# A change to a kernel

A Trainium2 kernel in raw Bass. Each change is traced through the code before it is run; then its result is given, and at the end why.

## The inputs

From the reference program:

~~~python
kernel_name = 'mk_prb_d1_jaxref_r4_f0e1e1'
~~~

The reference program's inputs, by name, type and shape:

~~~text
L0_attn_query: float32 [2, 2048, 256]
L0_attn_Wq: float32 [256, 256]
L0_attn_bq: float32 [256]
L0_attn_Wk: float32 [256, 256]
L0_attn_bk: float32 [256]
L0_attn_Wv: float32 [256, 256]
L0_attn_bv: float32 [256]
L0_attn_Wo: float32 [256, 256]
L0_attn_bo: float32 [256]
L0_attn_gq: float32 [256]
L0_attn_betaq: float32 [256]
L0_attn_gk: float32 [256]
L0_attn_betak: float32 [256]
L0_attn_gv: float32 [256]
L0_attn_betav: float32 [256]
L0_attn_go: float32 [256]
L0_attn_betao: float32 [256]
L0_attn_scale: float32 []
L0_ffn_router_w: float32 [8, 256]
L0_ffn_up_proj: float32 [8, 256, 512]
L0_ffn_down_proj: float32 [8, 256, 256]
~~~

## The kernel

This version passes the check below. Parts that the changes do not touch are left out, as marked.

~~~python
from contextlib import ExitStack
import numpy as np
import concourse.bass as bass
from concourse import mybir
F32 = mybir.dt.float32
F32R = mybir.dt.float32r
BF16 = mybir.dt.bfloat16
FP16 = mybir.dt.float16
I32 = mybir.dt.int32
ALU = mybir.AluOpType
ACT = mybir.ActivationFunctionType
AXX = mybir.AxisListType.X
P = 128
B, N, D = 2, 2048, 256
HEAD = 16
E, F = 8, 256
NT = B * N // P
NB = N // P
KC = D // P
G3, G4 = 3, 4
TOPK = 2
SLOT_TILES = (B * N * TOPK + E * (P - 1)) // P
QUADS = (SLOT_TILES - 1) // 4
SLOTS = SLOT_TILES * P
PADS = SLOTS - B * N * TOPK
PC = PADS // P
# ... lines 27 to 33 stand in the diff
PW = 2 * F
EPS = 1e-5
BIG = 1.0e38
BELOW_ALL = -3.0e38
OFFSETS = [0, 1, -1, 2, -2, 4, -4, 8, -8]
WARM = 16
POOL_PIECES, PIECE_STEP = 8, 5
LOOP = 12
LGT_PIECE, BIAS_PIECE, PAD_PIECE, XT_PIECE = 9, 13, 15, 17
XT_TILES = NT - RG
PAD_TILE = 3
LAG = 3
# ... lines 46 to 56 stand in the diff
        def sem(name):
            return ctx.enter_context(nc.semaphore(name))
        slot_x = nc.dram_tensor("slot_x", (SLOTS, ROW), F32, kind="Internal").ap()
        slot_y = nc.dram_tensor("slot_y", (Y_ROWS, D), F32, kind="Internal").ap()
        vec_d = nc.dram_tensor("vec_d", (2, G4 * D), F32, kind="Internal").ap()
        x_pairs = x.rearrange("b (a p) d -> p a b d", p=P)
# ... lines 63 to 71 left out
        def place_in(start):
            at = [start]
            def put(name, shape, dt=F32):
                t = nc.alloc_sbuf_tensor_at(name, shape, dt, offset=at[0])
                at[0] += int(np.prod(shape[1:])) * size[dt]
                at[0] += (-at[0]) % 64
                ends[start] = max(ends.get(start, 0), at[0])
                assert at[0] <= base + 4 * room, (name, at[0] - base - 4 * room)
                return t
            return put
        keep = place_in(base)
        thr_r = keep("thr_r", [P, G4 * D])
        bias_r = keep("bias_r", [P, G4 * D], F32R)
        wo_h = keep("wo_h", [P, KC, D], F32R)
        wo_l = keep("wo_l", [P, KC, D], F32R)
        scale_c = keep("scale_c", [P, 1])
        id_f = keep("id_f", [P, P])
        id_b = keep("id_b", [P, P], BF16)
        ones_r = keep("ones_r", [P, P], F32R)
        half_s = keep("half_s", [P, P], BF16)
        pick_s = keep("pick_s", [P, far_pick.shape[1]], BF16)
        mask_s = keep("mask_s", [P, P], BF16)
        neg_half = keep("neg_half", [P, NT])
        gates = keep("gates", [P, TOPK, NT])
        gwork = keep("gwork", [P, 3, NT])
        pos = keep("pos", [P, TOPK, NT], I32)
        owner_f = keep("owner_f", [P, SLOT_TILES])
        owner = keep("owner", [P, SLOT_TILES], I32)
        pad_i = keep("pad_i", [P, PC], I32)
        eps_c = keep("eps_c", [P, 1])
# ... lines 102 to 113 stand in the diff
        lgT = place_in(r_w + LGT_PIECE * 2 * PW * 4)("lgT", [E, NT * P])
        put = place_in(r_w + BIAS_PIECE * 2 * PW * 4)
        bias_f = put("bias_f", [2, G4 * D])
        bias_h = put("bias_h", [2, G4 * D], F32R)
        put = place_in(r_w + PAD_PIECE * 2 * PW * 4)
        pad_rows = put("pad_rows", [P, PC, ROW])
        w_rt = put("w_rt", [P, KC, E])
# ... lines 121 to 127 stand in the diff
        w_f = put("w_f", [P, KC, G4 * D])
        sgn_r = put("sgn_r", [P, G4 * D])
        xst = put("xst", [P, NT, 6])
        xsum, xdif, xm2, xmean, xvar, xrstd = (put(n, [P, NT]) for n in ("xsum", "xdif", "xm2", "xmean", "xvar", "xrstd"))
# ... lines 132 to 140 left out
        qT = place_in(r_q)("qT", [P, NT, KC * P], BF16)
        xT_q = place_in(r_q + XT_TILES * D * 2)("xT_q", [P, RG // 2, KC, P])
        put = place_in(r_q)
# ... lines 144 to 156 left out
        put = place_in(r_a)
# ... lines 158 to 161 left out
        ex = place_in(r_e)("ex", [P, 4, ROW])
        assert ends[r_e] >= ends[r_a]
        put = place_in(r_a)
# ... lines 165 to 168 left out
        ey = put("ey", [P, 4, D])
        put = place_in(r_a)
        o_spk = put("o_spk", [P, 2, B * D], BF16)
        oT = put("oT", [P, 2, B * KC, P], F32R)
        r_b = ends[r_e]
        put = place_in(r_b)
# ... lines 175 to 177 left out
        before_s = put("before_s", [P, P], BF16)
        ones_b = put("ones_b", [P, P], BF16)
        put = place_in(r_b)
# ... lines 181 to 187 stand in the diff
        x_ps = [banks[i] for i in range(4)]
        lgT_ps = [banks[4], banks[5]]
        lg_ps = banks[7]
        rank_ps = banks[7]
# ... lines 192 to 214 stand in the diff
        piece_in = [sem(f"piece_in{i}") for i in range(2)]
        ex_in = [sem(f"ex_in{i}") for i in range(4)]
        y_out = [sem(f"y_out{i}") for i in range(4)]
        y_in = [sem(f"y_in{c}") for c in range(YCH)]
        def num(i):
            return isinstance(i, int)
        def early(t, n):
            return num(t) and t < n
        def cut(ap2, start, width):
            return ap2[:, start:start + width] if num(start) else ap2[:, bass.ds(start, width)]
# ... lines 225 to 257 left out
        def loop(eng, n, unroll, body, peel):
            for t in range(peel):
                body(t, t)
            with eng.Fori(0, (n - peel) // unroll) as i:
                for u in range(unroll):
                    body(i * unroll + (peel + u), peel + u)
# ... lines 264 to 267 left out
        def _(sp):
            for c, (lo, hi) in enumerate(X_CHUNKS):
                for b in range(B):
                    sp.dma_start(xn[:, lo + b:hi:B, 0:D], x_pairs[:, lo // B:hi // B, b, :]).then_inc(x_in[c], 16)
            sp.wait_ge(s["two_set"], 1)
            sp.dma_start(vec_d.rearrange("i (p j) -> p i j", p=P), two_col[:, :, :]).then_inc(s["two_out"], 16)
            sp.wait_ge(s["two_out"], 16)
            sp.dma_start(thr_r[:, :], vec_d[0].partition_broadcast(P)).then_inc(s["two_back"], 16)
            sp.dma_start(sgn_r[:, :], vec_d[1].partition_broadcast(P)).then_inc(s["two_back"], 16)
            def load_piece(n, u):
                if not early(n, 2):
                    sp.wait_ge(s["pool_piece"], n - 1)
                sp.dma_start(ew_f[:, u, :], entry(pieces, n)).then_inc(piece_in[u], 16)
# ... lines 281 to 293 stand in the diff
                load_tile(j, j % 4)
# ... lines 295 to 305 stand in the diff
                sp.dma_start(xres[:, a * B:(a + 1) * B, :], x_pairs[:, a, :, :]).then_inc(s["xres_in"], 16)
            sp.wait_ge(s["up_done"], SLOT_TILES)
            sp.wait_ge(s["down_done"], SLOT_TILES)
            for r in range(4):
                sp.wait_ge(y_out[r], 16 * len(range(r, SLOT_TILES, 4)))
            for c in range(YCH):
                k = slice(c * NB // YCH, (c + 1) * NB // YCH)
                for b in range(B):
                    sp.dma_start(y_tok[:, k, b, :, :].rearrange("p a k d -> p a (k d)"), y_pairs[:, k, b, :]).then_inc(y_in[c], 16)
            for a in range(NB):
                if a < LATE:
                    sp.wait_ge(s["fin_done"], a + 1)
                else:
                    sp.wait_ge(s["late_done"], a - LATE + 1)
# ... lines 320 to 322 left out
        def _(act):
# ... lines 324 to 396 left out
            def keep_qT(t, m):
                act.wait_ge(s["q_turned"], t + 1)
                nc.scalar.activation(entry(qT, t), q_ps, ACT.Copy, bias=-1.0, scale=2.0).then_inc(s["qT_set"], 1)
# ... lines 400 to 407 left out
            def deviations(t, m):
                r = m // 2 % 2
                act.wait_ge(s["ssq_done"], G3 * (t + 1))
                nc.scalar.activation(std[:, r, :], ssq[:, r, :], ACT.Sqrt, scale=1.0 / D, bias=eps_c[:, 0:1]).then_inc(s["std_done"], 1)
# ... lines 412 to 434 left out
            def gate_act(j, m):
                act.wait_ge(s["up_done"], j + 1)
                if not early(j, 2):
                    act.wait_ge(s["hid_done"], j - 1)
                nc.scalar.activation(gact[:, m % 2, :], h_ps[m % 2][:, 0:F], ACT.Silu).then_inc(s["gact_done"], 1)
            def keep_exh(j, m):
                act.wait_ge(s["ex_turned"], j + 1)
                nc.scalar.activation(flat2(exT_h[:, m % 2, :, :]), ex_ps[m % 2], ACT.Copy).then_inc(s["exh_set"], 1)
            def keep_hidh(j, m):
                act.wait_ge(s["hid_turned"], j + 1)
                nc.scalar.activation(flat2(hidT_h[:, m % 2, :, :]), hT_ps[m % 2], ACT.Copy).then_inc(s["hidh_set"], 1)
            def keep_y(j, m, stored):
                act.wait_ge(s["down_done"], j + 1)
                if not early(j, 4):
                    act.wait_ge(y_out[m % 4], 16 * stored)
                nc.scalar.activation(ey[:, m % 4, :], y_ps[m % 2], ACT.Copy).then_inc(s["ey_done"], 1)
            def expert(j, m, i):
                gate_act(j, m)
                if not (num(j) and j >= SLOT_TILES - 2):
                    keep_exh(j + 2, m + 2)
                if not early(j, 1):
# ... lines 456 to 487 stand in the diff
                if a == 0:
                    act.wait_ge(s["ssq_done"], G3 * NT)
                else:
# ... lines 491 to 497 stand in the diff
                    act.wait_ge(y_in[a // (NB // YCH)], 16 * B)
# ... lines 499 to 510 stand in the diff
        @block.gpsimd
        def _(pool):
            g = nc.gpsimd
            order = [0]
            def step(ins):
                order[0] += 1
                ins.then_inc(s["pool_order"], 1)
            def settled():
                pool.wait_ge(s["pool_order"], order[0])
# ... lines 520 to 535 left out
            def piece_lower(n, m):
                pool.wait_ge(s["piece_h"], n + 1)
                g.tensor_tensor(piece(n, 1), ew_f[:, m % 2, :], piece(n, 0).bitcast(F32), ALU.subtract).then_inc(s["pool_piece"], 1)
# ... lines 539 to 542 left out
            for n in range(1, POOL_PIECES):
                if n == 4:
                    pool.wait_ge(s["w_halved"], 2 * KC)
                    g.tensor_tensor(wo_l[:, :, :], w_f[:, :, G3 * D:], wo_h[:, :, :].bitcast(F32), ALU.subtract).then_inc(s["wo_parted"], 1)
                piece_lower(n, n)
            pool.wait_ge(s["placed"], 1)
            for t in range(NT):
                if t + LEAD <= NT:
# ... lines 551 to 557 stand in the diff
                if t >= PAD_TILE:
# ... lines 559 to 573 stand in the diff
                    pool.wait_ge(s["w_spk"], B * (a - 1))
# ... lines 575 to 593 stand in the diff
        @block.vector
        def _(dve):
            v = nc.vector
            order = [0]
            def step(ins):
                order[0] += 1
                return ins.then_inc(s["dve_order"], 1)
            def settled():
                dve.wait_ge(s["dve_order"], order[0])
# ... lines 603 to 706 left out
            v.tensor_tensor(gwork[:, 0, :], best[:, 2, :], best[:, 0, :], ALU.subtract).then_inc(s["gap_set"], 1)
# ... lines 708 to 760 left out
                v.tensor_copy(pad_i[:, :], pad_f[:, :]).then_inc(s["pads_placed"], 1)
            def keep_exl(j, m):
                dve.wait_ge(s["exh_set"], j + 1)
                v.tensor_tensor(flat2(exT_l[:, m % 2, :, :]), ex_ps[m % 2], flat2(exT_h[:, m % 2, :, :]).bitcast(F32),
                                ALU.subtract).then_inc(s["exl_set"], 1)
# ... lines 766 to 768 left out
                v.tensor_tensor(piece(n, 1), ew_f[:, m % 2, :], piece(n, 0).bitcast(F32), ALU.subtract).then_inc(s["piece_l"], 1)
# ... lines 770 to 815 left out
            def hidden(j, m):
                dve.wait_ge(s["gact_done"], j + 1)
                v.tensor_tensor(hid[:, m % 2, :], gact[:, m % 2, :], h_ps[m % 2][:, F:2 * F], ALU.mult).then_inc(s["hid_done"], 1)
            def keep_hidl(j, m):
# ... lines 820 to 872 stand in the diff
                    v.scalar_tensor_tensor(y_tok[:, a, b, 0, :], y_tok[:, a, b, 0, :], gates[:, 0, a * B + b:a * B + b + 1],
                                           y_tok[:, a, b, 1, :], ALU.mult, ALU.add).then_inc(s["moe_added"], 1)
            def out_variance(a):
                dve.wait_ge(s["w_ssq"], B * (a + 1))
                v.tensor_scalar(veps[:, a % 2, 0:B], ssq[:, a % 2, 0:B], 1.0 / D, EPS, ALU.mult, ALU.add).then_inc(s["w_var"], 1)
# ... lines 878 to 901 stand in the diff
        @block.tensor
        def _(pe):
            mm = nc.tensor.matmul
            turn = nc.tensor.transpose
            def three(dst, a_h, a_l, b_h, b_l, first, last):
                mm(dst, a_h, b_h, start=first, stop=False)
                mm(dst, a_h, b_l, start=False, stop=False)
                return mm(dst, a_l, b_h, start=False, stop=last)
# ... lines 910 to 913 left out
            def turn_pair(i):
                if i >= 4:
                    pe.wait_ge(s["xT_ready"], i - 3)
                for r in range(2):
                    t = 2 * i + r
                    pe.wait_ge(s["xn_done"], t + 1)
                    for c in range(KC):
                        last = turn(x_ps[i % 4][:, (r * KC + c) * P:(r * KC + c + 1) * P], xn[:, t, c * P:(c + 1) * P], id_f[:, :])
                last.then_inc(s["x_turned"], 1)
            def logits(g):
# ... lines 924 to 927 left out
                for t in range(0, RG, n):
                    where, at = xT_part(g * RG + t)
                    for c in range(KC):
                        last = mm(lgT_ps[g % 2][0:E, t * P:(t + n) * P].rearrange("e (t k) -> e t k", k=P), w_rt[:, c, :],
# ... lines 932 to 953 left out
            def turn_q(t, m):
                pe.wait_ge(s["spk_done"], G3 * (t + 1))
                if not early(t, 1):
                    pe.wait_ge(s["qT_set"], t)
                for c in range(KC):
                    last = turn(q_ps[:, c * P:(c + 1) * P], qk_spk[:, m % 4, 0, c * P:(c + 1) * P], id_b[:, :])
                last.then_inc(s["q_turned"], 1)
            def project(t, m):
                r = m // 2 % 2
                pe.wait_ge(s["xl_set"], t + 1)
                if not early(t, 4):
                    pe.wait_ge(s["spk_done"], G3 * (t - 4) + 4 if m % 2 == 0 else G3 * (t - 4) + 3)
                for i in range(m % 2 * G3, (m % 2 + 1) * G3):
                    g = PAIR[i][1]
                    cols = slice(g * D, (g + 1) * D)
                    mm(proj_ps[r][i], ones_r[:, :], bias_r[:, cols], start=True, stop=False)
                    for c in range(KC):
                        last = three(proj_ps[r][i], xT_h[:, m % 2, c, :], xT_l[:, m % 2, c, :], w_h[:, c, cols], w_l[:, c, cols],
                                     False, c == KC - 1)
                    last.then_inc(s["proj_done"], 1)
            def sum_kv(t, m):
# ... lines 975 to 981 stand in the diff
                for c in range(B * KC):
                    mm(kv_ps[:, c * P:(c + 1) * P], far_v[:, 0:P], id_b[:, :], start=(c == 0), stop=False, skip_group_check=True)
            def project_and_sum(t, m, i):
# ... lines 985 to 987 left out
                if not early(t, 4):
# ... lines 989 to 999 left out
            def experts_of(j, n):
                _, es = nc.values_load_multi_w_load_instructions(
                    cut(owner[0:1, :], j, n), engines=[mybir.EngineType.PE], min_val=0, max_val=E - 1,
                    skip_runtime_bounds_check_because="a count of at most E - 1 experts' ends")
                return [ew[:, bass.ds(e * EP, EP), :, :] for e in es]
            def turn_ex(j, m, loaded):
                u = m % 4
                pe.wait_ge(ex_in[u], 16 * loaded)
                for c in range(KC):
                    last = turn(ex_ps[m % 2][:, c * P:(c + 1) * P], ex[:, u, c * P:(c + 1) * P], id_f[:, :])
                last.then_inc(s["ex_turned"], 1)
            def up_proj(j, m, w):
                u = m % 2
                pe.wait_ge(s["exl_set"], j + 1)
                for c in range(KC):
                    last = three(h_ps[u][:, :], exT_h[:, u, c, :], exT_l[:, u, c, :], w[:, c, 0, :], w[:, c, 1, :], c == 0, c == KC - 1)
                last.then_inc(s["up_done"], 1)
            def turn_hid(j, m):
                u = m % 2
                pe.wait_ge(s["hid_done"], j + 1)
                for c in range(KC):
                    last = turn(hT_ps[u][:, c * P:(c + 1) * P], hid[:, u, c * P:(c + 1) * P], id_f[:, :])
                last.then_inc(s["hid_turned"], 1)
            def down_proj(j, m, w):
# ... lines 1024 to 1031 stand in the diff
                                 w[:, KC, 1, c * D:(c + 1) * D], c == 0, c == KC - 1)
                last.then_inc(s["down_done"], 1)
            def expert(j, m, i, w, w_down):
                up_proj(j, m, w)
                if not (num(j) and j >= SLOT_TILES - 2):
                    turn_ex(j + 2, m + 2, i + 1 + (m % 4 >= 2))
                if not early(j, 2):
# ... lines 1039 to 1088 stand in the diff
                        last = mm(dst[:, g * P:(g + 1) * P], qT[:, a * B + b, c * P:(c + 1) * P], kv[:, g, :],
                                  start=False, stop=(g == B * KC - 1), skip_group_check=True)
                last.then_inc(s["s_done"], 1)
            def turn_o(a):
                u = a % 2
                pe.wait_ge(s["o_done"], a + 1)
# ... lines 1095 to 1122 stand in the diff
def position_tables():
    pos = np.arange(N)
    dist = np.abs(pos[:, None] - pos[None, :]).astype(np.float32)
    biased = np.maximum(np.ceil(np.log2((N - 1) / (dist + 1.0))), 0.0) + HEAD / 2
    blocks = biased.reshape(NB, P, NB, P).transpose(0, 2, 1, 3)
    toep = np.zeros((P, len(OFFSETS), P), np.float32)
    for n, k in enumerate(OFFSETS):
# ... lines 1130 to 1136 left out
    far_map = np.zeros((P, NB, P), np.float32)
    for a in range(NB):
        near = [a + k for k in near_blocks(a)]
# ... lines 1140 to 1153 left out
    toep, far_map, far_pick = position_tables()
# ... lines 1155 to 1163 left out
    ], axis=1).astype(np.float32)
# ... lines 1165 to 1192 left out
~~~

## The check

Each version is built for the chip and then run in the instruction-level simulator with its race detector on. The run must end, and the outputs must be finite and agree with the reference within bounds. A version can fail by a data race, a semaphore race, a deadlock, NaN or inf, wrong values, a read of memory that it has not written, or a refusal by the build. The simulator fills memory that was never written with NaN and refuses most reads of bytes that still belong to an earlier tile. The race detector takes semaphore waits and drains, with what follows from them, as order. Queue order serves between TensorE's matmuls and transposes, except in the row-tile case below; on another engine it does not order a compute instruction's write after an earlier compute instruction's read, whatever the distance. It also counts as data races, when nothing orders them, two engines on one PSUM bank and 32-partition quadrant, reads included; two matmuls from different row tiles of one tiling mode into one bank and quadrant; and two Pool instructions in which different Q7 cores both read or both write the same 16 partitions, the cores being counted from each operand's start partition. A wait on an engine's compute instruction covers its earlier compute instructions. Most reads of SBUF or PSUM bytes last written under another tensor's name are refused, padding included.

## Change 1, to the kernel above

~~~diff
--- before.py
+++ after.py
@@ -27,7 +27,7 @@
 ROW = D + 2
 Y_ROWS = TOPK * B * N + 2 * PADS
 X_CHUNKS = [(0, 4), (4, 8), (8, 16), (16, 24), (24, NT)]
-YCH = 4
+YCH = 8
 RG = 4
 EP = KC + 1
 PIECES = E * EP
@@ -46,11 +46,13 @@
 LATE = 11
 LEAD = 3
 FAR_ROWS = 5
+NA = 6
+FREED = 10
 def near_blocks(a):
     return [k for k in OFFSETS if 0 <= a + k < NB]
 def expert_blocks(a):
-    n = [min(max(k - LAG, 0) * 4 // 3, NB) for k in (a, a + 1)]
-    return range(*n)
+    n = [max(k - NA - LAG, 0) * NB // (NB - NA - LAG) for k in (a, a + 1)]
+    return range(*n) if a < NB else range(0)
 def spiking_moe(nc, x, w_all, router, bias, gain, beta, scale, experts, ident, ident_b, toep, far_map, far_pick,
                 head_mask, before, route_const, pad_mark, out):
     with ExitStack() as ctx:
@@ -102,12 +104,18 @@
         ssq, veps, std, inv_std = (keep(n, [P, 2, 2 * G3]) for n in ("ssq", "veps", "std", "inv_std"))
         rstd = keep("rstd", [P, 2, B])
         junk = keep("junk", [P, 2 * G3, D], BF16)
-        dest = keep("dest", [P, 4], I32)
+        dest = keep("dest", [P, SLOT_TILES], I32)
         far_v = keep("far_v", [P, B * D], BF16)
         kv = keep("kv", [P, B * KC, P], FP16)
         r_x = ends[base]
         xn = place_in(r_x)("xn", [P, NT, ROW])
         xres = place_in(r_x)("xres", [P, NT, D])
+        put = place_in(r_x)
+        toep_e = put("toep_e", [P, len(OFFSETS), P], BF16)
+        far_e = put("far_e", [P, NA * P], BF16)
+        o_spk_e = put("o_spk_e", [P, 2, B * D], BF16)
+        oT_e = put("oT_e", [P, 2, B * KC, P], F32R)
+        assert len(OFFSETS) * P * 2 + NA * P * 2 + 2 * B * D * 2 + 2 * B * KC * P * 4 <= FREED * ROW * 4
         r_w = ends[r_x]
         put = place_in(r_w)
         ew = put("ew", [P, PIECES, 2, PW], F32R)
@@ -121,7 +129,6 @@
         xT = place_in(r_w + XT_PIECE * 2 * PW * 4)("xT", [P, XT_TILES, KC, P])
         put = place_in(r_w)
         y_tok = put("y_tok", [P, NB, B, TOPK, D])
-        spk = put("spk", [P, NB, B, D])
         r_v = ends[r_w]
         v_spk = place_in(r_v)("v_spk", [P, NB * B * D], BF16)
         put = place_in(r_v)
@@ -181,7 +188,7 @@
         exT_h = put("exT_h", [P, 2, KC, P], F32R)
         exT_l = put("exT_l", [P, 2, KC, P], F32R)
         toep_s = put("toep_s", [P, len(OFFSETS), P], BF16)
-        far_s = put("far_s", [P, NB * P], BF16)
+        far_s = put("far_s", [P, (NB - NA) * P], BF16)
         banks = [ctx.enter_context(nc.psum_tensor(f"bank{i}", [P, 512], F32)) for i in range(8)]
         def part(bank, h):
             return banks[bank][:, D * h:D * h + D]
@@ -192,23 +199,31 @@
         proj_ps = [[part(3 * r + i // 2, i % 2) for i in range(2 * G3)] for r in range(2)]
         q_ps = banks[6][:, 0:P].bitcast(BF16)
         kv_ps = banks[7]
-        far_ps, half_ps = banks[0], banks[1]
+        far_ps = banks[0]
         ex_ps = [part(0, 0), part(1, 0)]
         h_ps = [banks[2], banks[3]]
         hT_ps = [part(4, 0), part(5, 0)]
         y_ps = [part(6, 0), part(7, 0)]
-        s_ps = [banks[2], banks[3]]
-        o_ps = [part(u, 0).bitcast(BF16) for u in range(2)]
-        w_ps = [banks[4], banks[5]]
+        o_ps = [part(u, 1).bitcast(BF16) for u in range(2)]
+        def s_ps(a):
+            return banks[2 + a % 2] if a < NA else banks[3 - (a - NA) % 2]
+        def w_ps(a, b):
+            return part(4 + 2 * (a % 2) + b, 1)
+        def o_spikes(a):
+            return (o_spk_e if a < NA else o_spk)[:, a % 2, :]
+        def o_turned(a):
+            return (oT_e if a < NA else oT)[:, a % 2, :, :]
+        def spk(a):
+            return qT[:, a * B:(a + 1) * B, :]
         names = """vec_in bias_in const_in router_in ident_in scale_in w_in small_in toep_in
             pool_set ones_set two_set two_out two_back w_summed b_summed w_signed w_halved w_parted wo_parted b_signed b_halved bias_set
             xstat_done xvar_done xrstd_done xn_done xs_ready x_turned xT_ready logitsT logitsT_set routed
             chosen_set ranked gap_set gate_exp gates_set placed pads_placed pads_marked pads_done scattered
             q_turned xh_set xl_set qT_set proj_done ssq_done std_done heron spk_done kv_done
-            piece_h piece_l pool_piece far_built far_set half_summed kv_less kv_set kv_fixed
+            piece_h piece_l pool_piece far_built far_set half_summed kv_set
             ex_turned exh_set exl_set sends_begun up_done gact_done hid_done hid_turned hidh_set hidl_set down_done ey_done dest_done
             dve_order pool_order w_gone
-            s_done o_done o_turned oT_set out_proj w_ssq w_var w_rstd w_spk gated moe_added spk_added fin_done late_done out_done xres_in""".split()
+            s_done o_done o_turned oT_set out_proj w_ssq w_var w_rstd w_spk gated moe_added spk_added fin_done late_done out_done xres_in xres_first scattered_first toep_first""".split()
         names.append("eps_set")
         s = {n: sem(n) for n in names}
         x_in = [sem(f"x_in{c}") for c in range(len(X_CHUNKS))]
@@ -281,13 +296,18 @@
             loop(sp, POOL_PIECES + 2, 2, lambda n, m: load_piece(n, m % 2), peel=4)
             for n in range(POOL_PIECES + 2, PIECES):
                 sp.wait_ge(s["piece_l"], n - 1 - POOL_PIECES)
+                if n == PIECES - 2:
+                    sp.wait_ge(s["scattered_first"], 16 * TOPK * FREED)
+                    sp.dma_start(toep_e[:, :, :], toep).then_inc(s["toep_first"], 16)
+                    sp.dma_start(far_e[:, :], far_map[:, 0:NA * P]).then_inc(s["toep_first"], 16)
                 sp.dma_start(ew_f[:, n % 2, :], pieces[:, n]).then_inc(piece_in[n % 2], 16)
             def load_tile(j, slot):
                 if not early(j, 4):
                     sp.wait_ge(s["ex_turned"], j - 3)
                     sp.wait_ge(s["dest_done"], j - 3)
                 sp.dma_start(ex[:, slot, :], entry(slot_x_tiles, j)).then_inc(ex_in[slot], 16)
-            sp.wait_ge(s["scattered"], 16 * TOPK * NT)
+            sp.wait_ge(s["scattered_first"], 16 * TOPK * FREED)
+            sp.wait_ge(s["scattered"], 16 * TOPK * (NT - FREED))
             sp.wait_ge(s["pads_done"], 16 * PC)
             sp.wait_ge(s["piece_l"], PIECES - POOL_PIECES)
             for j in range(8):
@@ -295,11 +315,13 @@
             sp.wait_ge(s["spk_done"], G3 * NT)
             sp.wait_ge(s["kv_done"], NT)
             sp.dma_start(toep_s[:, :, :], toep).then_inc(s["toep_in"], 16)
-            sp.dma_start(far_s[:, :], far_map).then_inc(s["toep_in"], 16)
-            with sp.Fori(0, QUADS - 2) as i:
-                sp.dma_start(xres[:, bass.ds(i * B, B), :], x_pairs[:, bass.ds(i, 1), :, :].rearrange("p a b d -> p (a b) d")).then_inc(s["xres_in"], 16)
-                for u in range(4):
-                    load_tile(i * 4 + (8 + u), u)
+            sp.dma_start(far_s[:, :], far_map[:, NA * P:]).then_inc(s["toep_in"], 16)
+            sp.wait_ge(s["out_proj"], B * NA)
+            for lo, hi, loaded in ((0, NA, "xres_first"), (NA, QUADS - 2, "xres_in")):
+                with sp.Fori(lo, hi) as i:
+                    sp.dma_start(xres[:, bass.ds(i * B, B), :], x_pairs[:, bass.ds(i, 1), :, :].rearrange("p a b d -> p (a b) d")).then_inc(s[loaded], 16)
+                    for u in range(4):
+                        load_tile(i * 4 + (8 + u), u)
             for j in range(4 * QUADS, SLOT_TILES):
                 load_tile(j, j % 4)
             for a in range(QUADS - 2, NB):
@@ -456,32 +478,11 @@
                     keep_hidh(j - 1, m - 1)
                 if not early(j, 2):
                     keep_y(j - 2, m - 2, i - 1 if m % 4 < 2 else i)
-            for t in (NT - 4, NT - 3):
-                keep_qT(t, t)
-            keep_exh(0, 0)
-            keep_exh(1, 1)
-            for j in range(8):
-                if j == 2:
-                    for t in (NT - 2, NT - 1):
-                        keep_qT(t, t)
-                expert(j, j, j // 4)
-            with act.Fori(2, QUADS) as i:
-                for u in range(4):
-                    expert(i * 4 + u, 8 + u, i)
-            for j in range(4 * QUADS, SLOT_TILES):
-                expert(j, j, j // 4)
-            act.wait_ge(s["far_built"], 1)
-            nc.scalar.activation(far_v[:, :], far_ps[:, :], ACT.Copy).then_inc(s["far_set"], 1)
-            keep_hidh(SLOT_TILES - 1, SLOT_TILES - 1)
-            for j in range(SLOT_TILES - 2, SLOT_TILES):
-                keep_y(j, j, j // 4)
-            act.wait_ge(s["gap_set"], 1)
-            nc.scalar.activation(gwork[:, 1, :], gwork[:, 0, :], ACT.Exp).then_inc(s["gate_exp"], 1)
             def keep_oT(a):
                 act.wait_ge(s["o_turned"], a + 1)
                 if a >= 2:
                     act.wait_ge(s["out_proj"], B * (a - 1))
-                nc.scalar.activation(oT[:, a % 2, :, :].rearrange("p c k -> p (c k)"), o_ps[a % 2], ACT.Copy).then_inc(s["oT_set"], 1)
+                nc.scalar.activation(o_turned(a).rearrange("p c k -> p (c k)"), o_ps[a % 2], ACT.Copy).then_inc(s["oT_set"], 1)
             def out_squares(a):
                 if a >= 2:
                     act.wait_ge(s["w_var"], a - 1)
@@ -491,7 +492,7 @@
                     act.wait_ge(s["w_ssq"], B * a)
                 act.wait_ge(s["out_proj"], B * (a + 1))
                 for b in range(B):
-                    nc.scalar.activation(junk[:, b, :], w_ps[a % 2][:, b * D:(b + 1) * D], ACT.Square,
+                    nc.scalar.activation(junk[:, b, :], w_ps(a, b), ACT.Square,
                                          accum_out=ssq[:, a % 2, b:b + 1]).then_inc(s["w_ssq"], 1)
             def gate_experts(a):
                 if a % (NB // YCH) == 0:
@@ -499,12 +500,39 @@
                 for b in range(B):
                     row = y_tok[:, a, b, 1, :]
                     nc.scalar.activation(row, row, ACT.Copy, scale=gates[:, 1, a * B + b:a * B + b + 1]).then_inc(s["gated"], 1)
-            for a in range(NB + 1):
-                if a == LAG:
-                    act.wait_ge(s["gates_set"], 1)
+            for t in (NT - 4, NT - 3, NT - 2):
+                keep_qT(t, t)
+            act.wait_ge(s["far_built"], 1)
+            nc.scalar.activation(far_v[:, :], far_ps[:, :], ACT.Copy).then_inc(s["far_set"], 1)
+            keep_qT(NT - 1, NT - 1)
+            act.wait_ge(s["gap_set"], 1)
+            nc.scalar.activation(gwork[:, 1, :], gwork[:, 0, :], ACT.Exp).then_inc(s["gate_exp"], 1)
+            nc.scalar.activation(junk[:, 2, 0:1], eps_c[:, 0:1], ACT.Silu)
+            for a in range(NA):
+                if a == NA - 1:
+                    keep_exh(0, 0)
+                    keep_exh(1, 1)
+                keep_oT(a)
+                if a >= 1:
+                    out_squares(a - 1)
+            gate_act(0, 0)
+            keep_exh(2, 2)
+            out_squares(NA - 1)
+            for j in range(1, 8):
+                expert(j, j, j // 4)
+            with act.Fori(2, QUADS) as i:
+                for u in range(4):
+                    expert(i * 4 + u, 8 + u, i)
+            for j in range(4 * QUADS, SLOT_TILES):
+                expert(j, j, j // 4)
+            keep_hidh(SLOT_TILES - 1, SLOT_TILES - 1)
+            for j in range(SLOT_TILES - 2, SLOT_TILES):
+                keep_y(j, j, j // 4)
+            act.wait_ge(s["gates_set"], 1)
+            for a in range(NA, NB + 1):
                 if a < NB:
                     keep_oT(a)
-                if 1 <= a <= NB:
+                if a > NA:
                     out_squares(a - 1)
                 for e in expert_blocks(a):
                     gate_experts(e)
@@ -551,7 +579,7 @@
                     pool.wait_ge(s["proj_done"], G3 * (t + LEAD))
                 for k in range(TOPK):
                     pool.indirect_dma_start(slot_x, bass.IndirectOffsetOnAxis(ap=pos[:, k, t:t + 1], axis=0),
-                                            xn[:, t, :], None).then_inc(s["scattered"], 16)
+                                            xn[:, t, :], None).then_inc(s["scattered_first" if t < FREED else "scattered"], 16)
                 if t == PAD_TILE:
                     pool.wait_ge(s["pads_placed"], 1)
                     pool.wait_ge(s["pads_marked"], 16)
@@ -559,15 +587,12 @@
                     for c in range(2 * (t - PAD_TILE), min(2 * (t - PAD_TILE) + 2, PC)):
                         pool.indirect_dma_start(slot_x, bass.IndirectOffsetOnAxis(ap=pad_i[:, c:c + 1], axis=0),
                                                 pad_rows[:, c, :], None).then_inc(s["pads_done"], 16)
-            def send(j, m):
+            def send(j):
                 pool.wait_ge(s["dest_done"], j + 1)
                 pool.wait_ge(s["ey_done"], j + 1)
                 pool.sem_inc(s["sends_begun"], 1)
-                pool.indirect_dma_start(slot_y, bass.IndirectOffsetOnAxis(ap=dest[:, m % 4:m % 4 + 1], axis=0),
-                                        ey[:, m % 4, :], None).then_inc(y_out[m % 4], 16)
-            loop(pool, 4 * QUADS, 4, send, peel=4)
-            for j in range(4 * QUADS, SLOT_TILES):
-                send(j, j)
+                pool.indirect_dma_start(slot_y, bass.IndirectOffsetOnAxis(ap=dest[:, j:j + 1], axis=0),
+                                        ey[:, j % 4, :], None).then_inc(y_out[j % 4], 16)
             def out_rstd(a):
                 pool.wait_ge(s["w_var"], a + 1)
                 if a >= 2:
@@ -575,19 +600,28 @@
                 g.tensor_tensor(rstd[:, a % 2, 0:B], veps[:, a % 2, 0:B], neg_half[:, 0:B], ALU.pow).then_inc(s["w_rstd"], 1)
             def add_spikes(a):
                 if a == 0:
-                    pool.wait_ge(s["xres_in"], 16 * NB)
+                    pool.wait_ge(s["xres_first"], 16 * NA)
+                if a == NA:
+                    pool.wait_ge(s["xres_in"], 16 * (NB - NA))
                 pool.wait_ge(s["w_spk"], B * (a + 1))
                 both = xres[:, a * B:(a + 1) * B, :]
-                g.tensor_tensor(both, both, spk[:, a, :, :], ALU.add).then_inc(s["spk_added"], 1)
+                g.tensor_tensor(both, both, spk(a), ALU.add).then_inc(s["spk_added"], 1)
             def finish(a):
                 pool.wait_ge(s["moe_added"], B * (a + 1))
                 if a < LATE:
                     pool.wait_ge(s["spk_added"], a + 1)
                 both = xres[:, a * B:(a + 1) * B, :]
                 g.tensor_tensor(both, both, y_tok[:, a, :, 0, :], ALU.add).then_inc(s["fin_done"], 1)
-            for a in range(NB):
+            for a in range(NA):
                 out_rstd(a)
-                if 1 <= a <= LATE:
+            for j in range(SLOT_TILES):
+                send(j)
+                if j >= 40 and j % 4 == 0 and (j - 40) // 4 < NA:
+                    add_spikes((j - 40) // 4)
+            for a in range(NA, NB + 1):
+                if a < NB:
+                    out_rstd(a)
+                if NA <= a - 1 < LATE:
                     add_spikes(a - 1)
                 for e in expert_blocks(a - 1):
                     finish(e)
@@ -820,53 +854,23 @@
                 dve.wait_ge(s["hidh_set"], j + 1)
                 v.tensor_tensor(flat2(hidT_l[:, m % 2, :, :]), hT_ps[m % 2], flat2(hidT_h[:, m % 2, :, :]).bitcast(F32),
                                 ALU.subtract).then_inc(s["hidl_set"], 1)
-            def row_places(j, m, i):
+            def row_places(j, m, loaded):
                 u = m % 4
-                if early(j, 4):
-                    dve.wait_ge(ex_in[u], 16)
-                else:
-                    dve.wait_ge(y_out[u], 16 * i)
-                v.scalar_tensor_tensor(dest[:, u:u + 1], ex[:, u, D + 1:D + 2], cut(owner_f, j, 1), ex[:, u, D:D + 1],
+                dve.wait_ge(ex_in[u], 16 * loaded)
+                v.scalar_tensor_tensor(cut(dest, j, 1), ex[:, u, D + 1:D + 2], cut(owner_f, j, 1), ex[:, u, D:D + 1],
                                        ALU.not_equal, ALU.add).then_inc(s["dest_done"], 1)
             def expert(j, m, i):
                 hidden(j, m)
                 if not (num(j) and j >= SLOT_TILES - 2):
                     keep_exl(j + 2, m + 2)
-                row_places(j, m, i)
+                    row_places(j + 2, m + 2, i + 1 + (m % 4 >= 2))
                 if not early(j, 1):
                     keep_hidl(j - 1, m - 1)
-            keep_exl(0, 0)
-            deviations(NT - 2, NT - 2, NT // 2 - 1)
-            spikes(NT - 2, NT - 2, 0)
-            keep_exl(1, 1)
-            spikes(NT - 2, NT - 2, 1)
-            for j in range(4):
-                expert(j, j, 0)
-                if j == 1:
-                    dve.wait_ge(s["kv_done"], NT)
-                    v.tensor_tensor(kv[:, :, :], kv_ps[:, :].rearrange("p (g k) -> p g k", k=P), heads, ALU.mult).then_inc(s["kv_set"], 1)
-            with dve.Fori(1, QUADS) as i:
-                for u in range(4):
-                    expert(i * 4 + u, 4 + u, i)
-            for j in range(4 * QUADS, SLOT_TILES):
-                expert(j, j, j // 4)
-            keep_hidl(SLOT_TILES - 1, SLOT_TILES - 1)
-            dve.wait_ge(s["half_summed"], 1)
-            half = spk[:, 0, :, :].rearrange("p b d -> p (b d)").rearrange("p (g k) -> p g k", k=P)
-            v.tensor_tensor(half, half_ps[:, :].rearrange("p (g k) -> p g k", k=P), heads, ALU.mult).then_inc(s["kv_less"], 1)
-            dve.wait_ge(s["kv_less"], 1)
-            v.tensor_tensor(kv[:, :, :], kv[:, :, :], half, ALU.add).then_inc(s["kv_fixed"], 1)
-            dve.wait_ge(s["gate_exp"], 1)
-            step(v.tensor_scalar(gwork[:, 2, :], gwork[:, 1, :], 1.0, None, ALU.add))
-            settled()
-            step(v.reciprocal(gates[:, 0, :], gwork[:, 2, :]))
-            settled()
-            v.tensor_tensor(gates[:, 1, :], gwork[:, 1, :], gates[:, 0, :], ALU.mult).then_inc(s["gates_set"], 1)
             def out_spike(a):
                 dve.wait_ge(s["s_done"], a + 1)
                 if a >= 2:
                     dve.wait_ge(s["o_turned"], a - 1)
-                v.tensor_scalar(o_spk[:, a % 2, :], s_ps[a % 2][:, :], scale_c[:, 0:1], 0.5, ALU.mult, ALU.is_ge).then_inc(s["o_done"], 1)
+                v.tensor_scalar(o_spikes(a), s_ps(a)[:, :], scale_c[:, 0:1], 0.5, ALU.mult, ALU.is_ge).then_inc(s["o_done"], 1)
             def add_experts(a):
                 dve.wait_ge(s["gated"], B * (a + 1))
                 for b in range(B):
@@ -878,24 +882,58 @@
             def spike_out(a):
                 dve.wait_ge(s["w_rstd"], a + 1)
                 for b in range(B):
-                    v.scalar_tensor_tensor(spk[:, a, b, :], w_ps[a % 2][:, b * D:(b + 1) * D], rstd[:, a % 2, b:b + 1],
+                    v.scalar_tensor_tensor(spk(a)[:, b, :], w_ps(a, b), rstd[:, a % 2, b:b + 1],
                                            thr_r[:, G3 * D:], ALU.mult, ALU.is_ge).then_inc(s["w_spk"], 1)
             def finish_late(a):
                 dve.wait_ge(s["w_spk"], B * (a + 1))
                 dve.wait_ge(s["fin_done"], a + 1)
                 both = xres[:, a * B:(a + 1) * B, :]
-                v.tensor_tensor(both, both, spk[:, a, :, :], ALU.add).then_inc(s["late_done"], 1)
+                v.tensor_tensor(both, both, spk(a), ALU.add).then_inc(s["late_done"], 1)
+            deviations(NT - 2, NT - 2, NT // 2 - 1)
+            spikes(NT - 2, NT - 2, 0)
+            spikes(NT - 2, NT - 2, 1)
+            dve.wait_ge(s["half_summed"], 1)
+            v.tensor_tensor(kv[:, :, :], kv_ps[:, :].rearrange("p (g k) -> p g k", k=P), heads, ALU.mult).then_inc(s["kv_set"], 1)
+            dve.wait_ge(s["gate_exp"], 1)
+            step(v.tensor_scalar(gwork[:, 2, :], gwork[:, 1, :], 1.0, None, ALU.add))
+            settled()
+            step(v.reciprocal(gates[:, 0, :], gwork[:, 2, :]))
+            settled()
+            v.tensor_tensor(gates[:, 1, :], gwork[:, 1, :], gates[:, 0, :], ALU.mult).then_inc(s["gates_set"], 1)
             dve.wait_ge(s["scale_in"], 16)
-            for a in range(NB + 2):
+            for a in range(NA):
+                out_spike(a)
+                if a >= 2:
+                    out_variance(a - 2)
+                    spike_out(a - 2)
+            for j in range(2):
+                keep_exl(j, j)
+                row_places(j, j, 1)
+            out_variance(NA - 2)
+            spike_out(NA - 2)
+            hidden(0, 0)
+            keep_exl(2, 2)
+            row_places(2, 2, 1)
+            out_variance(NA - 1)
+            spike_out(NA - 1)
+            for j in range(1, 4):
+                expert(j, j, 0)
+            with dve.Fori(1, QUADS) as i:
+                for u in range(4):
+                    expert(i * 4 + u, 4 + u, i)
+            for j in range(4 * QUADS, SLOT_TILES):
+                expert(j, j, j // 4)
+            keep_hidl(SLOT_TILES - 1, SLOT_TILES - 1)
+            for a in range(NA, NB + 2):
                 if a < NB:
                     out_spike(a)
-                if a >= 2:
+                if a - 2 >= NA:
                     out_variance(a - 2)
                 for e in expert_blocks(a - 2):
                     add_experts(e)
                 if a - 4 >= LATE:
                     finish_late(a - 4)
-                if a >= 2:
+                if a - 2 >= NA:
                     spike_out(a - 2)
             for a in range(NB + 2 - 4, NB):
                 finish_late(a)
@@ -975,7 +1013,7 @@
                 for c in range(KC):
                     g = (m % B) * KC + c
                     last = mm(kv_ps[:, g * P:(g + 1) * P], qk_spk[:, m % 4, 1, c * P:(c + 1) * P], cut(v_spk, t * D + c * P, P),
-                              start=False, stop=early(NT - 1 - t if num(t) else t, B), skip_group_check=True)
+                              start=False, stop=False, skip_group_check=True)
                 last.then_inc(s["kv_done"], 1)
             def open_kv():
                 pe.wait_ge(s["placed"], 1)
@@ -1024,8 +1062,6 @@
                 u = m % 2
                 if num(j) and j == 0:
                     pe.wait_ge(s["qT_set"], NT)
-                if num(j) and j == 1:
-                    pe.wait_ge(s["kv_set"], 1)
                 pe.wait_ge(s["hidl_set"], j + 1)
                 for c in range(KC):
                     last = three(y_ps[u], hidT_h[:, u, c, :], hidT_l[:, u, c, :], w[:, KC, 0, c * D:(c + 1) * D],
@@ -1039,50 +1075,26 @@
                     down_proj(j - 2, m - 2, w_down)
                 if not early(j, 1):
                     turn_hid(j - 1, m - 1)
-            pe.wait_ge(s["pads_placed"], 1)
-            w4 = experts_of(0, 4)
-            for t in (NT - 4, NT - 3):
-                turn_q(t, t)
-                sum_kv(t, t)
-            turn_ex(0, 0, 1)
-            turn_ex(1, 1, 1)
-            pe.wait_ge(s["pool_piece"], POOL_PIECES)
-            pe.wait_ge(s["piece_l"], PIECES - POOL_PIECES)
-            for j in range(4):
-                if j == 1:
-                    pe.wait_ge(s["spk_done"], G3 * (NT - 2) + 2)
-                if j == 2:
-                    for t in (NT - 2, NT - 1):
-                        turn_q(t, t)
-                        sum_kv(t, t)
-                expert(j, j, 0, w4[j], w4[j - 2])
-            with pe.Fori(1, QUADS) as i:
-                w8 = experts_of(i * 4 - 4, 8)
-                for u in range(4):
-                    expert(i * 4 + u, 4 + u, i, w8[4 + u], w8[2 + u])
-            w_end = experts_of(4 * QUADS - 4, SLOT_TILES - (4 * QUADS - 4))
-            for u in range(SLOT_TILES - 4 * QUADS):
-                expert(4 * QUADS + u, 4 * QUADS + u, QUADS, w_end[4 + u], w_end[2 + u])
-            for a in range(NB):
-                lead = NB - 1 - a
-                last = mm(far_ps[:, :], pick_s[:, lead:lead + P], v_spk[:, a * B * D:(a + 1) * B * D], start=(a == 0), stop=(a == NB - 1))
-            last.then_inc(s["far_built"], 1)
-            down_proj(SLOT_TILES - 2, SLOT_TILES - 2, w_end[-2])
-            turn_hid(SLOT_TILES - 1, SLOT_TILES - 1)
-            down_proj(SLOT_TILES - 1, SLOT_TILES - 1, w_end[-1])
-            pe.wait_ge(s["far_set"], 1)
-            mm(half_ps[:, :], half_s[:, :], far_v[:, :], start=True, stop=True).then_inc(s["half_summed"], 1)
-            pe.wait_ge(s["toep_in"], 32)
-            def attend(a, near):
-                dst = s_ps[a % 2]
+            def sum_far(lo, hi):
+                for a in range(lo, hi):
+                    lead = NB - 1 - a
+                    last = mm(far_ps[:, :], pick_s[:, lead:lead + P], v_spk[:, a * B * D:(a + 1) * B * D], start=(a == 0), stop=(a == NB - 1))
+                if hi == NB:
+                    last.then_inc(s["far_built"], 1)
+            def near_sum(a):
+                tables = toep_e if a < NA else toep_s
                 if a >= 2:
                     pe.wait_ge(s["o_done"], a - 1)
-                for n, k in enumerate(near):
-                    mm(dst[:, :], toep_s[:, OFFSETS.index(k), :], v_spk[:, (a + k) * B * D:(a + k + 1) * B * D],
+                for n, k in enumerate(near_blocks(a)):
+                    mm(s_ps(a)[:, :], tables[:, OFFSETS.index(k), :], v_spk[:, (a + k) * B * D:(a + k + 1) * B * D],
                        start=(n == 0), stop=False, skip_group_check=True)
-                mm(dst[:, :], far_s[:, a * P:(a + 1) * P], far_v[:, :], start=False, stop=False, skip_group_check=True)
+            def far_part(a):
+                return far_e[:, a * P:(a + 1) * P] if a < NA else far_s[:, (a - NA) * P:(a - NA + 1) * P]
+            def rest_of_sum(a):
+                dst = s_ps(a)
+                mm(dst[:, :], far_part(a), far_v[:, :], start=False, stop=False, skip_group_check=True)
                 if a == 0:
-                    pe.wait_ge(s["kv_fixed"], 1)
+                    pe.wait_ge(s["kv_set"], 1)
                 for b in range(B):
                     for c in range(KC):
                         g = b * KC + c
@@ -1095,28 +1107,79 @@
                 if a >= 2:
                     pe.wait_ge(s["oT_set"], a - 1)
                 for g in range(B * KC):
-                    last = turn(o_ps[u][:, g * P:(g + 1) * P], o_spk[:, u, g * P:(g + 1) * P], id_b[:, :])
+                    last = turn(o_ps[u][:, g * P:(g + 1) * P], o_spikes(a)[:, g * P:(g + 1) * P], id_b[:, :])
                 last.then_inc(s["o_turned"], 1)
             def project_out(a):
-                u = a % 2
                 pe.wait_ge(s["oT_set"], a + 1)
                 if a >= 2:
                     pe.wait_ge(s["w_spk"], B * (a - 1))
                 for b in range(B):
-                    dst = w_ps[u][:, b * D:(b + 1) * D]
+                    dst = w_ps(a, b)
                     mm(dst, ones_r[:, :], bias_r[:, G3 * D:], start=True, stop=False)
                     for c in range(KC):
-                        mm(dst, oT[:, u, b * KC + c, :], wo_h[:, c, :], start=False, stop=False)
-                        last = mm(dst, oT[:, u, b * KC + c, :], wo_l[:, c, :], start=False, stop=(c == KC - 1))
+                        mm(dst, o_turned(a)[:, b * KC + c, :], wo_h[:, c, :], start=False, stop=False)
+                        last = mm(dst, o_turned(a)[:, b * KC + c, :], wo_l[:, c, :], start=False, stop=(c == KC - 1))
                     last.then_inc(s["out_proj"], 1)
-            def block_out(a, near):
-                attend(a, near)
+            pe.wait_ge(s["pads_placed"], 1)
+            w4 = experts_of(0, 4)
+            pe.wait_ge(s["spk_done"], G3 * (NT - 2))
+            turn_q(NT - 4, NT - 4)
+            sum_kv(NT - 4, NT - 4)
+            sum_far(0, NB // 2)
+            turn_q(NT - 3, NT - 3)
+            sum_kv(NT - 3, NT - 3)
+            sum_far(NB // 2, NB - 1)
+            pe.wait_ge(s["toep_first"], 32)
+            near_sum(0)
+            turn_q(NT - 2, NT - 2)
+            sum_kv(NT - 2, NT - 2)
+            pe.wait_ge(s["spk_done"], G3 * (NT - 1) + 1)
+            sum_far(NB - 1, NB)
+            turn_q(NT - 1, NT - 1)
+            sum_kv(NT - 1, NT - 1)
+            near_sum(1)
+            pe.wait_ge(s["far_set"], 1)
+            mm(kv_ps[:, :], half_s[:, :], far_v[:, :], start=False, stop=True, skip_group_check=True).then_inc(s["half_summed"], 1)
+            for a in range(NA):
+                if a >= 2:
+                    near_sum(a)
+                rest_of_sum(a)
                 if a >= 1:
                     turn_o(a - 1)
                 if a >= 2:
                     project_out(a - 2)
-            for a in range(NB):
-                block_out(a, near_blocks(a))
+            turn_ex(0, 0, 1)
+            turn_ex(1, 1, 1)
+            turn_o(NA - 1)
+            project_out(NA - 2)
+            pe.wait_ge(s["pool_piece"], POOL_PIECES)
+            pe.wait_ge(s["piece_l"], PIECES - POOL_PIECES)
+            up_proj(0, 0, w4[0])
+            turn_ex(2, 2, 1)
+            project_out(NA - 1)
+            for j in range(1, 4):
+                expert(j, j, 0, w4[j], w4[j - 2])
+            with pe.Fori(1, QUADS) as i:
+                w8 = experts_of(i * 4 - 4, 8)
+                for u in range(4):
+                    expert(i * 4 + u, 4 + u, i, w8[4 + u], w8[2 + u])
+            w_end = experts_of(4 * QUADS - 4, SLOT_TILES - (4 * QUADS - 4))
+            for u in range(SLOT_TILES - 4 * QUADS):
+                expert(4 * QUADS + u, 4 * QUADS + u, QUADS, w_end[4 + u], w_end[2 + u])
+            pe.wait_ge(s["toep_in"], 32)
+            near_sum(NA)
+            down_proj(SLOT_TILES - 2, SLOT_TILES - 2, w_end[-2])
+            turn_hid(SLOT_TILES - 1, SLOT_TILES - 1)
+            near_sum(NA + 1)
+            down_proj(SLOT_TILES - 1, SLOT_TILES - 1, w_end[-1])
+            for a in range(NA, NB):
+                if a >= NA + 2:
+                    near_sum(a)
+                rest_of_sum(a)
+                if a > NA:
+                    turn_o(a - 1)
+                if a - 2 >= NA:
+                    project_out(a - 2)
             turn_o(NB - 1)
             project_out(NB - 2)
             project_out(NB - 1)
~~~

### Trace

1. Hunks in order.
   - YCH 4→8: the `y_in` semaphores.
   - `NA`, `FREED`, `expert_blocks`: output blocks split 6 early, 10 late.
   - `dest` becomes [P, SLOT_TILES]. `toep_e`, `far_e`, `o_spk_e`, `oT_e` are placed over `xn`. `spk` leaves and becomes a view of `qT`. `far_s` shrinks.
   - PSUM: `far_ps` bank 0; `half_ps` gone; `o_ps` moves to the second halves of banks 0 and 1; `w_ps(a,b)` to second halves of banks 4 to 7; `s_ps(a)` banks 2 and 3.
   - New semaphores `xres_first`, `scattered_first`, `toep_first`; `kv_less` and `kv_fixed` go.
   - SP: early table loads, split `scattered` waits, split `xres` loops.
   - ACT, Pool, DVE, PE: blocks 0 to 5 of the output stage run mostly before the experts; sends and row places are reordered.

2. Space of the early tables. `toep_e` 9*128*2 = 2304, `far_e` 6*128*2 = 1536, `o_spk_e` 2*512*2 = 2048, `oT_e` 2*4*128*4 = 4096: 9984 bytes. FREED*ROW*4 = 10*258*4 = 10320. Each size is a multiple of 64, so the padding adds nothing. The tables stay in tiles 0 to 9 of `xn`.

3. Are those tiles free? SP waits `s["scattered_first"], 16 * TOPK * FREED` = 320, exactly the 20 scatters with `t < FREED`, before the loads. The total wait adds 16*2*22 on `scattered`. `o_spk_e` is written by DVE after `s_done`, which follows PE's `toep_first` ≥ 32, so it inherits that order. `oT_e` by ACT follows `o_turned`. All ordered.

4. Does `xres` overwrite them too soon? SP waits `out_proj` ≥ B*NA = 12, after the last PE read of `oT_e` and the earlier near and far matmuls. The overwrite is ordered.

5. Deadlock question. SP reaches that wait after `load_tile(7)`, which needs `ex_turned` ≥ 4 and `dest_done` ≥ 4. PE does turn_ex(3) in expert(1), and DVE does row_places(3) in its expert(1); neither needs tile 8. project_out(5) precedes expert(1) on PE. `toep_s` waits only on `spk_done` and `kv_done`. Pool's out_rstd(0..5) needs `w_var`, supplied before expert(1). SLOT_TILES = 9208//128 = 71, QUADS = 17, so Pool's add_spikes calls come at j = 40, 44, ..., 60, and `xres_first` needs only loop trips 0 to 5. No cycle appears.

6. `spk(a)` over `qT`. spike_out(a) writes qT tiles 2a and 2a+1 after `w_rstd`, hence after `out_proj` of block a. PE read those tiles in rest_of_sum(a), earlier in its queue and before `s_done`. Each block reads only its own tiles, so this closes.

7. Bank 0 for `far_ps`: tiles 28 and 29 have r = 14%2 = 0, banks 0 to 2. PE waits `spk_done` ≥ 90 before sum_far, which frees those banks and also bank 2 for near_sum(0). near_sum(1) in bank 3 follows `spk_done` ≥ 94, past the first four spikes of the last pair. Whether v of tile 31 is among those four depends on `PAIR`, which is left out.

8. `kv_ps` in bank 7: the half matmul adds without start, then DVE reads it into `kv` after `half_summed`. project_out(1) writes bank 7 after PE waited `kv_set` in rest_of_sum(0). Closed.

9. Late blocks: near_sum(6) uses bank 3 (3-0). `h_ps[1]` was last read for j = 69, and PE's turn_hid(69) in expert(70) waited `hid_done` ≥ 70. near_sum(7) in bank 2 follows turn_hid(70), with `hid_done` ≥ 71. Ordered.

10. `hT_ps` and `w_ps` share banks 4 and 5; `y_ps` and `w_ps` share 6 and 7. turn_hid(0) waits hidden(0), which DVE issues after spike_out(4), and `gact_done` orders out_squares(4) too. down_proj(0) waits `hidl_set`, issued after spike_out(5). Both close.

11. The same question for banks 0 and 1: `ex_ps = [part(0, 0), part(1, 0)]` against `o_ps = [part(u, 1)...]`. PE at the end of the early loop, a = 5: near_sum(5) (`o_done` ≥ 4), rest_of_sum(5), turn_o(4) (`o_done` ≥ 5, `oT_set` ≥ 3) writes bank 0, then project_out(3) waits `oT_set` ≥ 4 and `w_spk` ≥ 4. Next is `turn_ex(0, 0, 1)`, writing bank 0; its only wait is `pe.wait_ge(ex_in[u], 16 * loaded)`.
    ACT's keep_oT(4) reads `o_ps[0]`, bank 0, after `o_turned` ≥ 5 and raises `oT_set` to 5. PE first waits `oT_set` ≥ 5 in project_out(4), two transposes groups and one turn_o later. Does `ex_in[0]` carry it? load_tile(0) waits on scatters, pads and `piece_l`; nothing printed there comes from keep_oT(4). So the PE write and the ACT read of bank 0, all quadrants, are unordered.

12. Bank 1 next: turn_ex(1) is safe against keep_oT(3) through `oT_set` ≥ 4. Then `turn_o(NA - 1)` = turn_o(5) writes bank 1, waiting `o_done` ≥ 6 and `oT_set` ≥ 4. keep_exh(1) on ACT and keep_exl(1) on DVE read `ex_ps[1]`, bank 1, after `ex_turned` ≥ 2. DVE issues out_spike(5) before keep_exl, so `o_done` ≥ 6 does not cover it; ACT issues keep_exh(1) after keep_oT(4), and PE waits for neither. A second unordered pair, PE write against two readers.

13. Do different halves of the bank excuse this? The Trainium skill's PSUM page says a different address in the same bank and quadrant still collides, reads included, and asks for guarding by bank and quadrant rather than address. All 128 partitions are touched by both sides.

14. Later handover: turn_ex(2) into bank 0 follows up_proj(0), which waited `exl_set` ≥ 1; keep_oT(4) precedes keep_exh(0) on ACT, so that one is ordered. At the late end turn_o(6) in bank 0 comes after `exl_set` waits of every tile. The gap exists only at the switch from early blocks to experts.

15. Weighing: space, the early overlays, the `qT` view and the waits hold where printed. The conflicts in banks 0 and 1 have no ordering wait on any schedule, and the detector judges by order, so it should report them. The bank 0 pair, turn_ex(0) against keep_oT(4), is met first. The forecast is a data race by PSUM bank conflict.

Verdict before the run: it fails with a data race (chance of passing: 9 in 100).

### Result

The version failed with a data race.

~~~text
PsumBankConflict: PSUM bank conflict (core 0): Activation READ(bank0) and the earlier PE WRITE(bank0) both use PSUM bank 0, partitions 0-31, and nothing orders them: the earlier instruction is PE instruction #1086 and engine Activation is only synchronized with PE instructions through #1074.
Prior Instruction I-4319 :  PE Matmult out=[dt.float32@bank0_set+128:[[512, 128], [1, 128]]] in=[dt.float32@id_f_54_set:[[128, 128], [1, 128]], dt.float32@ex_128_set+128:[[1032, 128], [1, 128]]] start_tensor_calc=True stop_tensor_calc=True is_transpose=True tile_size=(128, 128) tile_position=(0, 0)  update:S[ex_turned]++1
Current Instruction I-973 : ACT Activation wait:S[out_proj]>=6 out=[dt.float32r@oT_e_82_set:[[1024, 128], [1, 512]]] in=[dt.bfloat16@bank0_set+512:[[1024, 128], [1, 512]], 0, 1, 0] func=ActivationFunctionType.Copy  update:S[oT_set]++1
~~~

## Trying a fix

Step 11 found this pair: instruction #1086 is `turn_ex(0, 0, 1)` writing bank 0; `out_proj` >= 6 marks `keep_oT(4)`, ordered with PE only through #1074. PE needs `oT_set` >= 5 first. Step 12's bank 1 pair needs `exl_set` >= 2 before `turn_o(NA - 1)`.

~~~diff
--- before.py
+++ after.py
@@ -1149,6 +1149,8 @@
                 if a >= 2:
                     project_out(a - 2)
+            pe.wait_ge(s["oT_set"], NA - 1)
             turn_ex(0, 0, 1)
             turn_ex(1, 1, 1)
+            pe.wait_ge(s["exl_set"], 2)
             turn_o(NA - 1)
             project_out(NA - 2)
~~~

The first wait puts `keep_oT(4)` before the bank 0 write; the second puts both readers of tile 1 before `turn_o(5)`, since `keep_exl(1)` itself waits for `exh_set`. Neither closes a cycle: `keep_oT(4)` needs only `turn_o(4)` and `project_out(2)`, and `keep_exl(1)` needs only `turn_ex(1)` and blocks up to 3. The remaining risk is a fault hidden behind this one, such as the `v_spk` wait that rests on `PAIR`. A pass is likely. Chance of passing: 82 in 100.

The patched version deadlocked.

~~~text
DeadlockException: Deadlock detected!
simulate(): machine quiescent with 37 timeline(s) still parked — deadlock:
  core 0 I-1284: parked on DeviceAcquire { device: Engine { engine: Activation, component: WAIT_STAGE }, role: OTHER, parts: DeviceParts { mask: 65535, mode: 0 } }
  core 0 I-1284: parked on SemWait { wait: SyncWait { sync_type: semaphore, id: 180, ant_name: Some("out_proj"), wait_mode: sem_ge_imm, wait_value: Some(32), wait_reg: None }, receive_overhead_ns: 8 }
  core 0 I-1285: parked on DeviceAcquire { device: Engine { engine: Activation, component: WAIT_STAGE }, role: OTHER, parts: DeviceParts { mask: 65535, mode: 0 } }
  core 0 I-2092: parked on SemWait { wait: SyncWait { sync_type: semaphore, id: 182, ant_name: Some("w_var"), wait_mode: sem_ge_imm, wait_value: Some(15), wait_reg: None }, receive_overhead_ns: 8 }
[cut]
~~~

### A second try, on top of the first

The bank conflict is gone; a second fault that it hid now shows. In the list, which is cut, `out_proj` >= 32 is ACT's `out_squares(15)` and `w_var` >= 15 is Pool's `out_rstd(14)`. The new `expert_blocks` gives blocks 11 and 12 to index 14, blocks 13 to 15 to index 15. DVE's pass 15 calls `finish_late(11)`, which needs `fin_done` >= 12; Pool's `finish(11)` needs `moe_added` >= 24, raised only by DVE's `add_experts(11)` in pass 16. DVE waits on itself: `spike_out(13)` and `out_variance(14)` never run, so `project_out(15)` lacks `w_spk` >= 28. Pass 16 repeats the slip with `finish_late(12)`. Pool also puts `finish(11)` after `out_rstd(15)`, hence after DVE's pass 17 variance. A repair must put the late sums after the loop, keeping the new schedule.

~~~diff
--- before.py
+++ after.py
@@ -932,9 +932,7 @@
                 for e in expert_blocks(a - 2):
                     add_experts(e)
-                if a - 4 >= LATE:
-                    finish_late(a - 4)
                 if a - 2 >= NA:
                     spike_out(a - 2)
-            for a in range(NB + 2 - 4, NB):
+            for a in range(LATE, NB):
                 finish_late(a)
         @block.tensor
~~~

Blocks 11 to 15 are still finished once each, in order, so SP's `late_done` counts hold. When DVE reaches them it has issued every `add_experts`, `out_variance` and `spike_out`, so Pool can run `out_rstd(15)` and all of `finish`. Inside the loop each DVE wait now needs only earlier passes of DVE. No tile or bank changes hands. What stays open is a race or a wrong value that the deadlock hid in the last stores, which weighs little. Chance of passing: 86 in 100.

The patched version passed the check.

The passing run bears out both waits and the moved late sums together; no run tested the `exl_set` wait alone, and none was on a chip. Both faults are cured. `finish_late(11)` to `finish_late(13)` no longer overlap the loop. Some sentences of the tries err: `out_spike(5)` precedes `keep_exl(1)`, so "blocks up to 3" is false; `spike_out` needs `out_variance` of its own pass, not "only earlier passes". In pass 16 `add_experts(12)` already stands before `finish_late(12)`; that wait closes a cycle because Pool issues `finish(12)` after `out_rstd(15)`, which needs `out_variance(15)` of DVE's pass 17. So "repeats the slip" holds only in that DVE again waits for its own later work. That a repair "must" put the late sums after the loop is too strict: `finish_late(13)` closed no cycle where it stood in pass 17, and `finish_late(11)` and `finish_late(12)` could stand there too, after `out_variance(15)`.

## Why change 1 failed

The PSUM page and the check ask for order by bank and 32-partition quadrant, not by address, reads included. Before the change the output stage ran after all experts, behind their `exl_set` waits. For the second fault: in one engine's queue, a wait must not need, directly or through another engine, an increment that follows it there; the old `expert_blocks` added block 11 in DVE's pass 13, before `finish_late(11)`.

A chip would be harmed when the accesses overlap: the page measures PE write against ScalarE read as error 1004 with wrong reads. Not run.

The trace in hindsight. Steps 11 and 13 decided the first fault. The pair in step 12 also stands in the code, but no run reported it; the patched version orders it. The forecast named the right failure and missed the deadlock behind it: step 1 lists `expert_blocks`, yet step 5 looks for cycles only around the early blocks, so its "No cycle appears" is false for the version as a whole, and no step sets the new schedule against `finish_late`. Step 15's statement that the waits hold was therefore too wide. Step 7 rested on the left-out `PAIR`; the patched version passes with that wait unchanged, so the check found no fault there.

To carry over. When two phases that used a PSUM bank in turn are interleaved, list each bank's users in the new issue order and, at each switch, check that waits, with what follows from them, put the earlier accesses of every other engine to the same bank and quadrant, reads or writes, before the next one, whichever half they use. When a schedule function changes, recount in which pass, on every engine, each wait's increment is issued and what stands before it in that queue.
